# A change to a kernel

A Trainium2 kernel in raw Bass. Each change is traced through the code before it is run; then its result is given, and at the end why.

## The inputs

The reference program's inputs, by name, type and shape:

~~~text
L0_attn_hidden_states: float32 [1, 1024, 256]
L0_attn_ln1_w: float32 [256]
L0_attn_W_in: float32 [256, 770]
L0_attn_conv_w: float32 [4, 512]
L0_attn_conv_b: float32 [512]
L0_attn_dt_bias: float32 [2]
L0_attn_A_log: float32 [2]
L0_attn_D: float32 [2]
L0_attn_norm_w: float32 [256]
L0_attn_W_out: float32 [256, 256]
L0_attn_ln2_w: float32 [256]
L0_attn_w1: float32 [256, 1024]
L0_attn_w3: float32 [256, 1024]
L0_attn_w2: float32 [1024, 256]
L0_ffn_factors: float32 [8, 256, 256]
L0_ffn_bias: float32 [256]
L1_attn_W_Q: float32 [32, 256, 64]
L1_attn_W_K: float32 [8, 256, 64]
L1_attn_W_V: float32 [8, 256, 64]
L1_attn_W_O: float32 [8, 64, 256]
L1_ffn_gate_w: float32 [8, 256]
L1_ffn_w1: float32 [8, 704, 256]
L1_ffn_w3: float32 [8, 704, 256]
L1_ffn_w2: float32 [8, 256, 704]
~~~

## The kernel

This version passes the check below. Parts that the changes do not touch are left out, as marked.

~~~python
from contextlib import ExitStack
import numpy as np
import concourse.bass as bass
from concourse import mybir
F32 = mybir.dt.float32
F32R = mybir.dt.float32r
BF16 = mybir.dt.bfloat16
I32 = mybir.dt.int32
U32 = mybir.dt.uint32
ALU = mybir.AluOpType
ACT = mybir.ActivationFunctionType
AX_X = mybir.AxisListType.X
P = 128
T = 1024
TT = T // P
D = 256
KD = D // P
GT = 4
GROUPS = TT // GT
GW = GT * P
EPS = 1e-5
H_SSD = 2
N_IN = 770
CONV_BLOCKS = 4
TAPS = 4
FF = 1024
FB = FF // P
RANK = 8
HEADS = 8
DH = 64
QH = 32 // HEADS
QKV = HEADS * DH
QB = QKV // P
E = 8
I = 704
IH = I // 2
IB = (I + P - 1) // P
ILAST = I - (IB - 1) * P
TOP = 2
TILES_MAX = TOP * T // P + E - 1
SLOT_TILES = E * TT + 1
SLOT_W = D + 4
MASK = -1.0e30
C_LN1, C_NORM, C_LN2, C_CONVW, C_CONVB, C_DTB, C_ALOG, C_D = 0, 2, 4, 6, 22, 26, 28, 30
N_SMALL = 32
C_IDENT, C_LE, C_GT, C_LT, C_ONES, C_NEGS, C_NEGA, C_IOTA = 0, 128, 256, 384, 512, 640, 768, 896
C_TOKEN = C_IOTA + 24
N_CONST = C_TOKEN + TT + 1
def build(nc, x_in, small_in, const_in, w_in, w_out, f_w13, f_w2, factors, ffn_bias, wq, wk, wv, wo,
          gate, m_w1, m_w3, m_w2, m_w2t, out):
    slots_in = nc.dram_tensor("expert_in", [SLOT_TILES * P, SLOT_W], F32, kind="Internal").ap()
    with ExitStack() as ctx:
        def sb(name, cols, dt=F32):
            return ctx.enter_context(nc.sbuf_tensor(name, [P, cols], dt))
        def sem(name):
            return ctx.enter_context(nc.semaphore(name))
        def view(tensor, start, *dims):
            n = int(np.prod(dims))
            a = tensor[:, start:start + n]
            if len(dims) == 2:
                return a.rearrange("p (a b) -> p a b", a=dims[0])
            if len(dims) == 3:
                return a.rearrange("p (a b c) -> p a b c", a=dims[0], b=dims[1])
            return a
        def overlay(name, below, cols):
            with ExitStack() as scope:
                if below:
                    scope.enter_context(nc.sbuf_tensor(name + "_below", [P, below], F32))
# ... lines 69 to 74 stand in the diff
                 for name, below in (("qkv_w_hi", WQ_AT + KD * QKV), ("qkv_w_lo", FAC_AT + KD * D))]
        hT_lo = view(overlay("hT_lo", WQ_AT + QH * KD * QKV + KD * T, KD * T), 0, KD, T)
        A_AT = WQ_AT + QH * KD * QKV + 2 * KD * T
        ffn_a = [view(overlay(name, A_AT + i * FB * GW, FB * GW), 0, FB, GW) for i, name in enumerate(("ffn_a_hi", "ffn_a_lo"))]
        early = sb("early", 2 * E * KD * I)
        k_lo = view(overlay("k_lo", QB * T, QB * T), 0, QB, T)
        fw13_split = [view(overlay(name, below, 2 * KD * FF), 0, 2 * KD, FF)
                      for name, below in (("ffn_w_hi", E * IB * D - 2 * KD * FF), ("ffn_w_lo", 0))]
        fw2_split = [view(overlay(name, below, FB * D), 0, FB, D)
                     for name, below in (("ffn_w2_hi", 2 * KD * FF + FB * D), ("ffn_w2_lo", 2 * KD * FF))]
        mid = sb("mid", E * IB * D)
        at = 0
        win_sb = view(early, at, KD, N_IN); at += FAC_AT
        fac_sb = view(early, at, RANK, KD * D); at += RANK * KD * D
        wq_sb = view(early, at, QH, KD * QKV); at += QH * KD * QKV
        zs = view(early, at, KD, T); kv_at = at; at += KD * T
        yg = view(early, at, KD, T); at += KD * T
        xpad = view(early, at, CONV_BLOCKS, T + TAPS - 1)
        at += CONV_BLOCKS * (T + TAPS - 1)
        cv = view(early, at, CONV_BLOCKS, T)
        at += CONV_BLOCKS * T
        assert at <= 2 * E * KD * I
        mixed_w = view(early, FAC_AT, KD, D)
        ffn_act = [early[:, i * GW:(i + 1) * GW] for i in range(2)]
        qkv_src = [early[:, c:c + KD * QKV] for c in (WQ_AT, kv_at, kv_at + KD * QKV)]
        ew1 = view(early, 0, E, KD * I)
        ew3 = view(early, E * KD * I, E, KD * I)
        at = 0
        fw13 = mid[:, at:at + 2 * KD * FF].rearrange("p (w k n) -> p w k n", w=2, k=KD); at += 2 * KD * FF
        fw2 = view(mid, at, FB, D); at += FB * D
        wout_sb = view(mid, at, KD, D); at += KD * D
        tok = view(mid, at, 2, 2 * P); at += 4 * P
        ddx = view(mid, at, 2, H_SSD * P); at += 4 * P
        ramp = view(mid, at, 2, H_SSD * P); at += 4 * P
        decays = view(mid, at, 2, 4 * P); at += 8 * P
        mt = view(mid, at, 2, H_SSD * P); at += 4 * P
        ce = view(mid, at, 2, H_SSD * P); at += 4 * P
        sq = view(mid, at, 2, H_SSD * P); at += 4 * P
        state = view(mid, at, 2, H_SSD, P); at += 2 * H_SSD * P
        assert at <= E * IB * D
        qT = view(mid, 0, QB, T)
        v_sb = view(mid, 2 * QB * T, TT, QKV)
        ew2 = view(mid, 0, E, IB * D)
        q_split = view(overlay("q_split", 5120, HEADS * P), 0, HEADS, P)
        work = sb("work", 7 * 1024)
        wo_sb = view(work, 6144, QB, D)
        sgate = [view(work, 0, GW), view(work, GW, GW)]
        at = 0
        xs = view(work, at, 2, SLOT_W); at += 2 * SLOT_W
        eg = view(work, at, 2, IH); at += I
        ea = view(work, at, 2, I); at += 2 * I
        eaT = view(work, at, 2, IB, P); at += 2 * IB * P
        ey = view(work, at, 2, D); at += 2 * D
        assert at <= 7 * 1024
        cst = sb("cst", N_CONST)
        ident, le_m, gt_m, lt_m, ones = (cst[:, c:c + P] for c in (C_IDENT, C_LE, C_GT, C_LT, C_ONES))
        iota = cst[:, C_IOTA:C_IOTA + 24]
        small = sb("small", N_SMALL)
        bias_sb = sb("bias_sb", D)
        gate_t = sb("gate_sb", KD * E); gate_sb = view(gate_t, 0, KD, E)
        ident_b = sb("ident_b", P, BF16)
        neg_s = sb("neg_s", H_SSD * P, BF16)
        neg_a = sb("neg_a", P, BF16)
        stats_t = sb("stats", TT * 6); stats = view(stats_t, 0, TT, 6)
        mv_t = sb("mv", TT * 2); mv = view(mv_t, 0, TT, 2)
        veps = sb("veps", TT); rstd = sb("rstd", TT)
        veps2 = sb("veps2", TT); rstd2 = sb("rstd2", TT)
        mhalf = sb("mhalf", TT)
        idle_act = veps2
        pad = sb("pad", SLOT_W)
        dts_t = sb("dts", 10 * TT * H_SSD)
        dts = [view(dts_t, i * TT * H_SSD, TT, H_SSD) for i in range(10)]
        ea_log = sb("ea_log", H_SSD)
        dec_t = sb("dec", 2 * TT * H_SSD)
        dec = view(dec_t, 0, 2, TT, H_SSD)
        nmax = sb("nmax", TT * HEADS)
        psums = sb("psums", TT * HEADS)
        pinv = sb("pinv", TT * HEADS)
        rt_t = sb("rt", 8 * TT * E)
        prob_e, top_v, chosen = (view(rt_t, i * TT * E, TT, E) for i in range(3))
# ... lines 155 to 172 left out
        hT_hi = view(overlay("hT_hi", 2 * TT * D, KD * T), 0, KD, T)
# ... lines 174 to 181 left out
        zT = view(hT_t, 1024, QB, P)
# ... lines 183 to 185 left out
        split_t = sb("split", 4 * KD * I, F32R)
        split_w = [[view(split_t, (w * 2 + part) * KD * I, KD, I) for part in range(2)] for w in range(2)]
        xsT_t = sb("xsT", 4 * D, F32R)
        xsT = [[view(xsT_t, (2 * part + b) * D, KD, P) for b in range(2)] for part in range(2)]
        ps = ctx.enter_context(nc.psum_tensor("ps", [P, 8, 512], F32))
# ... lines 191 to 196 left out
        s_e13, s_e2 = sem("expert_w13_loaded"), sem("expert_w2_loaded")
# ... lines 198 to 219 left out
        s_qkv, s_qa, s_qd = sem("qkv"), sem("qkv_scalar"), sem("qkv_vector")
        s_qhi, s_qs = sem("q_hi"), sem("q_split")
        s_sc, s_max, s_pr, s_pt, s_pT, s_pv = (sem(n) for n in (
            "scores", "row_max", "exponentials", "probs_transposed", "pT", "attended"))
        s_pinv, s_pn = sem("sum_reciprocal"), sem("probs_normalised")
        s_zT, s_ao, s_x3 = sem("zT"), sem("attn_out"), sem("x3")
        s_rT, s_rTc, s_lg, s_lmax, s_lexp, s_chosen, s_cnt = (sem(n) for n in (
            "routed_transposed", "routed_T", "logits", "logit_max", "logit_exp", "chosen", "counts"))
        s_slots, s_scat, s_table, s_dest = sem("slots"), sem("scattered"), sem("tile_table"), sem("destinations")
        s_now, s_idle = sem("slot_tails_ready"), sem("pool_waited")
        s_xs = [sem(f"slot_tile_loaded{b}") for b in range(2)]
        s_ext, s_exT, s_eg, s_eu, s_esg, s_ea = (sem(n) for n in (
            "slot_tile_transposed", "slot_tile_T", "expert_gate", "expert_up", "expert_silu", "expert_act"))
        s_eat, s_eaa, s_ead, s_ey, s_eyc = (sem(n) for n in (
            "act_transposed", "act_T_scalar", "act_T_vector", "expert_y", "expert_y_copied"))
        s_eys = sem("expert_y_scattered")
        s_xhi, s_eid = sem("slot_tile_hi"), sem("tile_experts")
        s_hTlo, s_fwhi, s_fwlo = sem("feature_major_lo"), sem("ffn_w_hi"), sem("ffn_w_lo")
        s_ahi, s_alo, s_f2hi, s_f2lo = (sem(n) for n in ("ffn_act_hi", "ffn_act_lo", "ffn_w2_hi", "ffn_w2_lo"))
        s_pwhi, s_pwlo = sem("qkv_w_hi"), sem("qkv_w_lo")
        s_whi = [sem(f"expert_w{w}_hi") for w in (1, 3)]
        s_wlo = [sem(f"expert_w{w}_lo") for w in (1, 3)]
        s_out = sem("residual_stored")
        s_dve, s_act, s_pool = sem("vector_chain"), sem("scalar_chain"), sem("pool_chain")
        FILLS = GROUPS * 12
        W_PARTS = ((0, 0), (1, 0), (0, 1))
        PARTS = ((0, 0), (0, 1), (1, 0))
        def is_k(q):
            return 4 <= q % 12 < 8
        def scalar_fills(q):
            return sum(is_k(i) or i % 2 == 0 for i in range(q + 1))
        def vector_fills(q):
            return sum(is_k(i) or i % 2 == 1 for i in range(q + 1))
        def qv_dst(q):
            g, j = divmod(q, 12)
            if j < 4:
                return qT[:, j, g * GW:(g + 1) * GW], float(DH) ** -0.5
            return v_sb[:, g * GT + j - 8, :], 1.0
        def k_parts(q):
            g, j = divmod(q, 12)
            c = slice(g * GW, (g + 1) * GW)
            for h in range(2):
                half, other = slice(h * DH, (h + 1) * DH), slice((1 - h) * DH, (2 - h) * DH)
                n = 2 * (j - 4) + h
                yield half, k_hi[half, n, c], k_hi[other, n, c], k_lo[half, j - 4, c]
        block = ctx.enter_context(nc.Block())
        PH_MIX, PH_FFN, PH_FAC, PH_ATT, PH_MOE = range(5)
        NORMS = [(PH_MIX, 0), (PH_MIX, 1), (PH_FFN, 0), (PH_FFN, 1), (PH_FAC, 0), (PH_ATT, 0), (PH_FAC, 1), (PH_ATT, 1)]
        def norms_to(ph, g):
            return NORMS.index((ph, g)) + 1
        def mixer_bank(t):
            return ps[:, 3 + t // 2, (t % 2) * D:(t % 2 + 1) * D]
        def mixing_bank(t):
            at = (t % 2) * D
            return ps[:, 2 + t // 2 if t < GT else (t - GT) // 2, at:at + D]
        IN_FILLS = [(g, fb) for g in range(GROUPS) for fb in range(2, 6)] + [(g, fb) for g in range(GROUPS)
                                                                            for fb in range(2)]
        LAST = TILES_MAX - 1
        @block.sync
        def _(sp):
            xv = x_in.rearrange("(t p) d -> p t d", p=P)
            for g in range(GROUPS):
                sp.dma_start(x[:, g * GT:(g + 1) * GT, :], xv[:, g * GT:(g + 1) * GT, :]).then_inc(s_x[g], 16)
            sp.dma_start(win_sb, w_in.rearrange("(k p) n -> p k n", p=P)).then_inc(s_win, 16)
            sp.dma_start(wout_sb, w_out.rearrange("(k p) n -> p k n", p=P)).then_inc(s_mixw, 16)
            sp.dma_start(fac_sb, factors).then_inc(s_fac, 16)
            sp.dma_start(wq_sb, wq).then_inc(s_wq, 16)
            sp.dma_start(fw13, f_w13).then_inc(s_ffnw, 16)
            sp.dma_start(fw2, f_w2.rearrange("(f p) n -> p f n", p=P)).then_inc(s_ffnw, 16)
            sp.dma_start(bias_sb[:, :], ffn_bias).then_inc(s_gate, 16)
            sp.dma_start(gate_sb, gate).then_inc(s_gate, 16)
            sp.wait_ge(s_pad, 1)
            for e in range(E):
                sp.dma_start(slots_in[e * T:(e + 1) * T, :].rearrange("(t p) w -> p t w", p=P),
                             pad[:, :].unsqueeze(1).broadcast_to([P, TT, SLOT_W])).then_inc(s_padded, 16)
            sp.dma_start(slots_in[E * T:, :], pad[:, :]).then_inc(s_padded, 16)
            sp.wait_ge(s_r2, TT)
            for dst, w in zip(qkv_src[1:], (wk, wv)):
                sp.dma_start(dst, w.rearrange("p k n -> p (k n)")).then_inc(s_kv, 16)
            sp.wait_ge(s_x1, TT)
# ... lines 300 to 306 stand in the diff
                sp.dma_start(ew3[:, e], m_w3[:, e]).then_inc(s_e13, 16)
            sp.dma_start(out[T:, :], pad[:, 0:D]).then_inc(s_out, 16)
# ... lines 309 to 319 stand in the diff
            sp.wait_ge(s_pv, TT * HEADS // 2)
            for e in range(below_v, E):
                sp.dma_start(ew2[:, e, 0:(IB - 1) * D], m_w2[:, e]).then_inc(s_e2, 16)
            sp.dma_start(mid[0:ILAST, :].rearrange("p (e r) -> p e r", e=E)[:, :, (IB - 1) * D:],
                         m_w2t).then_inc(s_e2, 16)
            sp.wait_ge(s_x3, TT)
            sp.dma_start(out[(TT - 1) * P:T, :], x[:, TT - 1, :]).then_inc(s_out, 16)
            def load_slots(i, b):
                tile = nc.sync.value_load(region[0:1, bass.ds(i, 1)], min_val=0, max_val=SLOT_TILES - 1)
                sp.dma_start(xs[:, b], slots_in[bass.ts(tile, P), :]).then_inc(s_xs[b], 16)
            sp.wait_ge(s_table, 1)
            sp.wait_ge(s_scat, TOP * TT * 16)
            for b in range(2):
                load_slots(b, b)
            with sp.Fori(0, LAST // 2 - 1) as j:
                for b in range(2):
                    sp.wait_ge(s_ext, 2 * j + b + 1)
                    sp.wait_ge(s_dest, 2 * j + b + 1)
                    load_slots(2 * j + b + 2, b)
            sp.wait_ge(s_ext, LAST - 1)
            sp.wait_ge(s_dest, LAST - 1)
            load_slots(LAST, 0)
            sp.wait_ge(s_eys, 16 * TILES_MAX)
        @block.gpsimd
        def _(pool):
            n_pool = [0]
            def link(ins):
                n_pool[0] += 1
                ins.then_inc(s_pool, 1)
                pool.wait_ge(s_pool, n_pool[0])
            nc.gpsimd.memset(mhalf[:, :], -0.5).then_inc(s_pool0, 1)
            nc.gpsimd.memset(xpad[:, :, 0:TAPS - 1], 0.0).then_inc(s_pool0, 1)
            pool.wait_ge(s_pool0, 2)
            nc.gpsimd.memset(pad[:, 0:D], 0.0)
            nc.gpsimd.memset(pad[:, D + 1:D + 2], -1.0)
            nc.gpsimd.memset(pad[:, D + 2:], 0.0)
            def by_head(a):
                return a.rearrange("p (h l) -> p h l", h=H_SSD)
            def along(a):
                return a.unsqueeze(2).broadcast_to([P, H_SSD, P])
            def rstds(ph, g):
                pool.wait_ge(s_var, norms_to(ph, g))
                c = slice(g * GT, (g + 1) * GT)
                nc.gpsimd.tensor_tensor(rstd[:, c], veps[:, c], mhalf[:, c], ALU.pow).then_inc(s_rstd, 1)
                if ph == PH_MIX:
                    pool.wait_ge(s_var2, g + 1)
                    nc.gpsimd.tensor_tensor(rstd2[:, c], veps2[:, c], mhalf[:, c],
                                            ALU.pow).then_inc(s_rstd2, 1)
            for g in range(GROUPS):
                rstds(PH_MIX, g)
            pool.wait_ge(s_const, 16)
            nc.gpsimd.tensor_copy(pad[:, D:D + 1], cst[:, C_TOKEN + TT:C_TOKEN + TT + 1]).then_inc(s_pad, 1)
            pool.wait_ge(s_fac, 16)
            for r in range(1, RANK):
                link(nc.gpsimd.tensor_tensor(fac_sb[:, 0], fac_sb[:, 0], fac_sb[:, r], ALU.add))
            nc.gpsimd.tensor_scalar(fac_sb[:, 0], fac_sb[:, 0], float(1.0 / np.sqrt(RANK)), None,
                                    ALU.mult).then_inc(s_fsum, 1)
            for c in range(TT):
                b = c % 2
                if c == 0:
                    pool.wait_ge(s_dtv, 4)
                if c >= 2:
                    pool.wait_ge(s_front_seg, c - 1)
                nc.gpsimd.tensor_tensor(by_head(ramp[:, b]), le_m.unsqueeze(1).broadcast_to([P, H_SSD, P]),
                                        along(dts[1][:, c, :]), ALU.mult).then_inc(s_ramp, 1)
                if c == 0:
                    pool.wait_ge(s_dd, 1)
                pool.wait_ge(s_tok, c + 1)
                if c >= 2:
                    pool.wait_ge(s_y, c - 1)
                    pool.wait_ge(s_st, c - 1)
                if c < TT - 1:
                    nc.gpsimd.tensor_tensor(by_head(ddx[:, b]), tok[:, b, 0:P].unsqueeze(1).broadcast_to([P, H_SSD, P]),
                                            along(dts[2][:, c, :]), ALU.mult).then_inc(s_ddx, 1)
                if c > 0:
                    pool.wait_ge(s_exp, c + 1)
                    nc.gpsimd.tensor_tensor(by_head(ce[:, b]), cv[:, 2:4, c * P:(c + 1) * P],
                                            by_head(decays[:, b, 2 * P:]), ALU.mult).then_inc(s_ce, 1)
            pool.wait_ge(s_yv, 1)
            nc.gpsimd.tensor_tensor(rstd2[:, :], veps2[:, :], mhalf[:, :], ALU.pow).then_inc(s_yr, 1)
            rstds(PH_FFN, 0)
            pool.wait_ge(s_f2hi, 1)
            nc.gpsimd.tensor_tensor(fw2_split[1], fw2, fw2_split[0].bitcast(F32), ALU.subtract).then_inc(s_f2lo, 1)
            rstds(PH_FFN, 1)
            for t in range(TT):
                pool.wait_ge(s_r2, t + 1)
                nc.gpsimd.tensor_tensor(x[:, t, :], x[:, t, :], xn[:, t, :], ALU.add).then_inc(s_xr, 1)
            pool.wait_ge(s_wq, 16)
            for r in range(1, QH):
                ins = nc.gpsimd.tensor_tensor(wq_sb[:, 0], wq_sb[:, 0], wq_sb[:, r], ALU.add)
                if r < QH - 1:
                    link(ins)
            ins.then_inc(s_wqsum, 1)
            pool.wait_ge(s_gate, 32)
            for g in range(GROUPS):
                rstds(PH_FAC, g)
                for t in range(g * GT, (g + 1) * GT):
                    pool.wait_ge(s_hh, GT * (norms_to(PH_FAC, g) - 1) + t % GT + 1)
                    nc.gpsimd.tensor_tensor(x[:, t, :], x[:, t, :], bias_sb[:, :], ALU.add).then_inc(s_xb, 1)
                rstds(PH_ATT, g)
            def split_queries(m):
                i, pair = divmod(m, HEADS // 2)
# ... lines 422 to 431 stand in the diff
                                            q_split[half, 2 * pair + h, :].bitcast(F32), ALU.subtract).then_inc(s_qs, 1)
# ... lines 433 to 440 stand in the diff
                if i + 1 < TT:
                    for pair in range(2):
                        split_queries((i + 1) * HEADS // 2 + pair)
                if i >= 2:
                    t = i - 2
                    pool.wait_ge(s_slots, t + 1)
                    for k in range(TOP):
                        nc.gpsimd.indirect_dma_start(
                            out=slots_in, out_offset=bass.IndirectOffsetOnAxis(ap=slot_i[:, t, k:k + 1], axis=0),
                            in_=slot_rows[:, t, :], in_offset=None).then_inc(s_scat, 16)
                if 1 <= i <= TT:
                    t = i - 1
                    pool.wait_ge(s_var, GROUPS * PH_MOE + t + 1)
                    nc.gpsimd.tensor_tensor(rstd[:, t:t + 1], veps[:, t:t + 1], mhalf[:, t:t + 1],
                                            ALU.pow).then_inc(s_rstd, 1)
                    pool.wait_ge(s_rstd, GROUPS * PH_MOE + t + 1)
                if i + 1 < TT:
                    if i >= 2:
                        pool.wait_ge(s_scat, (i - 1) * TOP * 16)
                    for pair in range(2, 4):
                        split_queries((i + 1) * HEADS // 2 + pair)
            def return_rows(i, b, first=False):
                pool.wait_ge(s_eyc, i + 1)
                if not first:
                    pool.wait_ge(s_eys, 16 * i)
                    pool.wait_ge(s_idle, i)
                nc.gpsimd.tensor_tensor(rstd2[:, 0:1], mhalf[:, 0:1], mhalf[:, 0:1], ALU.mult).then_inc(s_idle, 1)
                nc.gpsimd.indirect_dma_start(
                    out=out, out_offset=bass.IndirectOffsetOnAxis(ap=dest_now[:, b:b + 1], axis=0),
                    in_=ey[:, b], in_offset=None, compute_op=ALU.add).then_inc(s_eys, 16)
            pool.wait_ge(s_out, (TT + 1) * 16)
            return_rows(0, 0, first=True)
            return_rows(1, 1)
            with pool.Fori(1, LAST // 2) as j:
                for b in range(2):
                    return_rows(2 * j + b, b)
            return_rows(LAST, 0)
        @block.scalar
        def _(act):
            n_act = [0]
            def link(ins):
                n_act[0] += 1
                ins.then_inc(s_act, 1)
                act.wait_ge(s_act, n_act[0])
            def feature_major(ph, g, scale_col=None):
                act.wait_ge(s_tr, norms_to(ph, g))
                for k in range(KD):
                    dst = (hT_hi if ph in (PH_FFN, PH_ATT) else hT)[:, k, g * GW:(g + 1) * GW]
                    if scale_col is None:
                        last = nc.scalar.copy(dst, ps[:, k, :])
                    else:
                        last = nc.scalar.activation(dst, ps[:, k, :], ACT.Copy,
                                                    scale=small[:, scale_col + k:scale_col + k + 1])
                last.then_inc(s_hT, 1)
            act.dma_start(cst[:, 0:P], const_in[:, 0:P]).then_inc(s_ident, 16)
            act.dma_start(small[:, :], small_in).then_inc(s_small, 16)
            act.dma_start(cst[:, P:], const_in[:, P:]).then_inc(s_const, 16)
            act.wait_ge(s_pool0, 2)
            nc.scalar.activation(psums[:, 0:1], mhalf[:, 0:1], ACT.Copy)
            act.wait_ge(s_small, 16)
            feature_major(PH_MIX, 0, C_LN1)
            feature_major(PH_MIX, 1, C_LN1)
            def projected(q):
                g, fb = IN_FILLS[q]
                act.wait_ge(s_proj, q + 1)
                bank = ps[:, 2 + q % 4, :]
                if fb < 2:
                    last = nc.scalar.activation(zs[:, fb, g * GW:(g + 1) * GW], bank, ACT.Silu)
                else:
                    c = fb - 2
                    nc.scalar.copy(xpad[:, c, TAPS - 1 + g * GW:TAPS - 1 + (g + 1) * GW], bank)
                    last = nc.scalar.activation(
                        cv[:, c, g * GW:(g + 1) * GW], bank, ACT.Identity,
                        scale=small[:, C_CONVW + 4 * c + 3:C_CONVW + 4 * c + 4],
                        bias=small[:, C_CONVB + c:C_CONVB + c + 1])
                last.then_inc(s_evac, 1)
            def convolved(g):
                for c in range(CONV_BLOCKS):
                    act.wait_ge(s_conv, g * 12 + 8 + c + 1)
                    a = cv[:, c, g * GW:(g + 1) * GW]
# ... lines 521 to 558 left out
            for f in range(FB):
                c = slice(f * P, (f + 1) * P)
# ... lines 561 to 586 left out
            for q in range(FILLS):
# ... lines 588 to 591 left out
                if is_k(q):
                    act.wait_ge(s_qkv, q + 1)
                    for half, hi, hi_other, lo in k_parts(q):
                        nc.scalar.copy(hi, ps[half, 2 + q % 6, :])
                        last = nc.scalar.copy(hi_other, ps[half, 2 + q % 6, :])
                    last.then_inc(s_qa, 1)
                elif q % 2 == 0:
                    act.wait_ge(s_qkv, q + 1)
                    dst, scale = qv_dst(q)
                    nc.scalar.activation(dst, ps[:, 2 + q % 6, :], ACT.Copy, scale=scale).then_inc(s_qa, 1)
# ... lines 602 to 655 left out
            def weights_hi(e, w):
                nc.scalar.copy(split_w[w][0].rearrange("p k n -> p (k n)").unsqueeze(1),
                               (ew1, ew3)[w][:, bass.ds(e, 1), :]).then_inc(s_whi[w], 1)
# ... lines 659 to 675 left out
            act.wait_ge(s_e13, 2 * E * 16)
# ... lines 677 to 702 left out
        def _(dve):
# ... lines 704 to 709 left out
            def variances(ph, src, g, given=0):
# ... lines 711 to 722 left out
                c = slice(g * GT, (g + 1) * GT)
# ... lines 724 to 743 left out
            for g in range(GROUPS):
                c = slice(g * GT, (g + 1) * GT)
# ... lines 746 to 845 left out
            def feature_major_lo(ph, g):
                dve.wait_ge(s_hT, norms_to(ph, g))
                c = slice(g * GW, (g + 1) * GW)
# ... lines 849 to 856 left out
            def ffn_w_lo(f):
                dve.wait_ge(s_fwhi, f + 1)
                c = slice(f * P, (f + 1) * P)
# ... lines 860 to 924 left out
            for q in range(FILLS):
# ... lines 926 to 932 left out
                if is_k(q):
                    dve.wait_ge(s_qa, scalar_fills(q))
                    for half, hi, hi_other, lo in k_parts(q):
                        last = V.tensor_tensor(lo, ps[half, 2 + q % 6, :], hi.bitcast(F32), ALU.subtract)
                    last.then_inc(s_qd, 1)
                elif q % 2:
                    dve.wait_ge(s_qkv, q + 1)
                    dst, scale = qv_dst(q)
                    V.tensor_scalar(dst, ps[:, 2 + q % 6, :], scale, None, ALU.mult).then_inc(s_qd, 1)
# ... lines 942 to 1047 left out
            def weights_lo(i, w, e):
                dve.wait_ge(s_whi[w], i + 1)
                hi, lo = (a.rearrange("p k n -> p (k n)").unsqueeze(1) for a in split_w[w])
                V.tensor_tensor(lo, (ew1, ew3)[w][:, bass.ds(e, 1), :], hi.bitcast(F32),
# ... lines 1052 to 1095 left out
        def _(pe):
            mm = nc.tensor.matmul
# ... lines 1098 to 1115 left out
            for q, (g, fb) in enumerate(IN_FILLS):
                if q < 2 * CONV_BLOCKS and q % CONV_BLOCKS == 0:
                    pe.wait_ge(s_hT, g + 1)
                if q == CONV_BLOCKS:
                    for t in range(TT):
                        for k in range(KD):
                            last = mm(ps[:, 6, 64 + H_SSD * t:64 + H_SSD * (t + 1)], hT[:, k, t * P:(t + 1) * P],
# ... lines 1123 to 1126 left out
                for k in range(KD):
                    last = mm(ps[:, 2 + q % 4, :], win_sb[:, k, fb * P:(fb + 1) * P],
# ... lines 1129 to 1132 left out
            mm(ps[:, 6, 0:16], gt_m, da, start=True, stop=True)
            mm(ps[:, 6, 16:32], ones, da, start=True, stop=True).then_inc(s_decp, 1)
            def front(c):
                cols = slice(c * P, (c + 1) * P)
# ... lines 1137 to 1150 left out
                mm(ps[:, 2, 0:2 * P], gt_m, rmp, start=True, stop=False)
                mm(ps[:, 2, 0:2 * P], ident_b[:, :], neg_s[:, :], start=False, stop=True)
                mm(ps[:, 2, 2 * P:4 * P], ones, rmp, start=True, stop=True).then_inc(s_front_seg, 1)
                if c >= 1:
                    pe.wait_ge(s_mt, c)
                mm(ps[:, 1, 0:2 * P], cv[:, 1, cols], cv[:, 2:4, cols], start=True, stop=True).then_inc(s_front_g, 1)
            def back(c):
# ... lines 1158 to 1160 left out
                if c < TT - 1:
                    pe.wait_ge(s_ddx, c + 1)
                    mm(ps[:, 5, 0:2 * P], tok[:, b, P:2 * P], ddx[:, b], start=True, stop=True).then_inc(s_st, 1)
# ... lines 1164 to 1166 left out
                last = mm(ps[:, 3 + b, 0:2 * P], tok[:, b, 0:P], mt[:, b], start=True, stop=(c == 0))
                if c:
                    pe.wait_ge(s_ce, c)
                    for h in range(H_SSD):
                        last = mm(ps[:, 3 + b, h * P:(h + 1) * P], state[:, b, h], ce[:, b, h * P:(h + 1) * P],
                                  start=False, stop=(h == 1))
                last.then_inc(s_y, 1)
            def square_sum(c):
                pe.wait_ge(s_sq, c + 1)
                for h in range(H_SSD):
                    last = mm(ps[:, 7, c:c + 1], sq[:, c % 2, h * P:(h + 1) * P], ones[:, 0:1],
# ... lines 1178 to 1188 left out
            for t in range(TT):
                for k in range(KD):
                    last = mm(mixer_bank(t), yg[:, k, t * P:(t + 1) * P], wout_sb[:, k, :],
# ... lines 1192 to 1194 left out
            def mixing(g):
                pe.wait_ge(s_fsum, 1)
                pe.wait_ge(s_hT, norms_to(PH_FAC, g))
                for t in range(g * GT, (g + 1) * GT):
                    for k in range(KD):
                        last = mm(mixing_bank(t), hT[:, k, t * P:(t + 1) * P], mixed_w[:, k, :],
                                  start=(k == 0), stop=(k == KD - 1))
                    last.then_inc(s_mx, 1)
            pe.wait_ge(s_ffnw, 32)
            pe.wait_ge(s_r2, TT)
            for g in range(GROUPS):
                pe.wait_ge(s_hT, norms_to(PH_FFN, g))
                for f in range(FB):
                    q = g * FB + f
                    if q >= 2:
                        pe.wait_ge(s_fa, q - 1)
                    pe.wait_ge(s_fwlo, f + 1)
                    for w in range(2):
                        for part, (pw, ph) in enumerate(W_PARTS):
                            if f == 0 and ph:
                                pe.wait_ge(s_hTlo, g + 1)
                            for k in range(KD):
                                last = mm(ps[:, 2 + 2 * w + q % 2, :],
                                          fw13_split[pw][:, w * KD + k, f * P:(f + 1) * P],
                                          hT_split[ph][:, k, g * GW:(g + 1) * GW],
                                          start=(part == 0 and k == 0), stop=(part == 2 and k == KD - 1))
                    last.then_inc(s_gu, 1)
                transposes(*((PH_FFN, 1) if g == 0 else (PH_FAC, 0)))
                for t in range(g * GT, (g + 1) * GT):
                    if t == TT - 2:
                        mixing(0)
                    if t >= 2:
                        pe.wait_ge(s_x1, t - 1)
                    if t % GT == 0:
                        pe.wait_ge(s_ahi, (g + 1) * FB)
                        pe.wait_ge(s_f2lo, 1)
                    for part, (pw, pa) in enumerate(W_PARTS):
                        if t % GT == 0 and pa:
                            pe.wait_ge(s_alo, (g + 1) * FB)
                        for f in range(FB):
                            last = mm(ps[:, 6 + t % 2, 0:D], ffn_a[pa][:, f, (t % GT) * P:(t % GT + 1) * P],
                                      fw2_split[pw][:, f, :], start=(part == 0 and f == 0),
                                      stop=(part == 2 and f == FB - 1))
                    last.then_inc(s_fo, 1)
            transposes(PH_ATT, 0)
            pe.wait_ge(s_pwlo, 3)
            for q in range(GROUPS * 12):
                g, j = divmod(q, 12)
                if q == 1:
                    transposes(PH_FAC, 1)
                if q == 3:
                    mixing(1)
                if q == 9:
                    transposes(PH_ATT, 1)
                if j == 0:
                    pe.wait_ge(s_hT, norms_to(PH_ATT, g))
                if q == 0:
                    pe.wait_ge(s_x2, GT)
                if q == 4:
                    pe.wait_ge(s_x1, TT)
                if q >= 6:
                    if is_k(q - 6) or q % 2:
                        pe.wait_ge(s_qd, vector_fills(q - 6))
                    else:
                        pe.wait_ge(s_qa, scalar_fills(q - 6))
                bank = ps[:, 2 + q % 6, :]
                for part, (pw, ph) in enumerate(W_PARTS):
                    if j == 0 and ph:
                        pe.wait_ge(s_hTlo, GROUPS + g + 1)
                    for k in range(KD):
                        ends = dict(start=(part == 0 and k == 0), stop=(part == 2 and k == KD - 1))
                        if j < 8:
                            at = k * QKV + (j % 4) * P
                            last = mm(bank, qkv_w[pw][:, j // 4, at:at + P], hT_split[ph][:, k, g * GW:(g + 1) * GW],
                                      **ends)
                        else:
                            t = g * GT + j - 8
                            last = mm(bank, hT_split[ph][:, k, t * P:(t + 1) * P],
                                      qkv_w[pw][:, 2, k * QKV:(k + 1) * QKV], **ends)
                last.then_inc(s_qkv, 1)
            pe.wait_ge(s_qa, scalar_fills(FILLS - GT - 1))
# ... lines 1276 to 1282 stand in the diff
                for a in range(i // 4 + 1):
# ... lines 1284 to 1290 stand in the diff
                   start=False, stop=True).then_inc(s_sc, 1)
            def probs_transposed(u):
                i, n = divmod(u, HEADS)
                pe.wait_ge(s_pn, u + 1)
                if u >= 1:
                    pe.wait_ge(s_pT, u)
                for j in range(i + 1):
                    last = nc.tensor.transpose(ps[:, 4 + j // 4, (j % 4) * P:(j % 4 + 1) * P],
                                               probs[u % 4][:, j * P:(j + 1) * P], ident)
                last.then_inc(s_pt, 1)
            def attended(m):
                i, pair = divmod(m, HEADS // 2)
                pe.wait_ge(s_pT, 2 * m + 2)
                if pair == 0 and i >= 2:
                    pe.wait_ge(s_slots, i - 1)
                for j in range(i + 1):
                    for h in range(2):
                        n = 2 * pair + h
                        last = mm(ps[h * DH:(h + 1) * DH, 6 + i % 2, pair * P:(pair + 1) * P],
                                  v_sb[:, j, n * DH:(n + 1) * DH], pT[(2 * m + h) % 4][:, j * P:(j + 1) * P],
                                  start=(j == 0), stop=(j == i))
                last.then_inc(s_pv, 1)
            def attention_out(i):
                pe.wait_ge(s_zT, i + 1)
                for c in range(QB):
                    last = mm(ps[:, 6 + i % 2, 0:D], zT[:, c, :], wo_sb[:, c, :], start=(c == 0), stop=(c == QB - 1))
                last.then_inc(s_ao, 1)
            pe.wait_ge(s_wo, 16)
            def route_transposed(i):
                pe.wait_ge(s_hh, TT * PH_MOE + i + 1)
                for k in range(KD):
                    last = nc.tensor.transpose(ps[:, 6 + i % 2, k * P:(k + 1) * P], hh[:, i, k * P:(k + 1) * P], ident)
                last.then_inc(s_rT, 1)
            def route_logits(i):
                pe.wait_ge(s_rTc, i + 1)
                for k in range(KD):
                    last = mm(ps[:, 6 + i % 2, D:D + E], routed_T[:, i % 2, k * P:(k + 1) * P], gate_sb[:, k, :],
                              start=(k == 0), stop=(k == KD - 1))
                last.then_inc(s_lg, 1)
            def route_counts(i):
                pe.wait_ge(s_chosen, i + 1)
                mm(ps[:, 6 + i % 2, D + E:D + 2 * E], lt_m, chosen[:, i, :], start=True, stop=True)
                mm(ps[:, 6 + i % 2, D + 2 * E:D + 3 * E], ones, chosen[:, i, :], start=True, stop=True).then_inc(s_cnt, 1)
            pe.wait_ge(s_gate, 32)
            for u in range((TT + 1) * HEADS + 5):
                if u < TT * HEADS:
                    scores(u)
                if u == 3:
                    pe.wait_ge(s_qa, scalar_fills(FILLS - 1))
                    pe.wait_ge(s_qd, vector_fills(FILLS - 1))
                if 3 <= u < TT * HEADS + 3:
                    probs_transposed(u - 3)
                if HEADS <= u < (TT + 1) * HEADS and u % HEADS == 5:
                    attention_out(u // HEADS - 1)
                if HEADS <= u < (TT + 1) * HEADS and u % HEADS == 7:
                    route_transposed(u // HEADS - 1)
                if u >= 2 * HEADS and u % HEADS == 0:
                    route_logits(u // HEADS - 2)
                if u >= 2 * HEADS and u % HEADS == 4:
                    route_counts(u // HEADS - 2)
                if 4 <= u < TT * HEADS + 4 and u % 2:
                    attended((u - 4) // 2)
            def expert_x(i, b):
                pe.wait_ge(s_xs[b], 8 * (i - b) + 16)
                for k in range(KD):
                    last = nc.tensor.transpose(ps[:, 7, k * P:(k + 1) * P], xs[:, b, k * P:(k + 1) * P], ident)
                last.then_inc(s_ext, 1)
            def expert_up(i, b):
                pe.wait_ge(s_exT, i + 1)
                for w, done in enumerate((s_eg, s_eu)):
                    pe.wait_ge(s_wlo[w], i + 1)
                    for a in range(2):
                        for k in range(KD):
                            for px, pw in PARTS:
                                last = mm(ps[:, 2 * w + a, 0:IH], xsT[px][b][:, k, :],
                                          split_w[w][pw][:, k, a * IH:(a + 1) * IH],
                                          start=(k == 0 and px == pw), stop=(k == KD - 1 and px == 1))
                    last.then_inc(done, 1)
            def expert_aT(i, b):
                pe.wait_ge(s_ea, i + 1)
                for c in range(IB):
                    w = min(P, I - c * P)
# ... lines 1373 to 1375 left out
            def expert_down(i, b, first=False):
# ... lines 1377 to 1382 left out
                for c in range(IB):
                    w = min(P, I - c * P)
                    last = mm(ps[:, 6, 0:D], eaT[0:w, b, c, :], we[0:w, c, :], start=(c == 0), stop=(c == IB - 1))
                last.then_inc(s_ey, 1)
            pe.wait_ge(s_e13, 2 * E * 16)
# ... lines 1388 to 1423 left out
def kernel(**inputs):
# ... lines 1425 to 1437 left out
    heads_q = a["L1_attn_W_Q"].reshape(HEADS, QH, KD, P, DH).transpose(3, 1, 2, 0, 4).reshape(P, QH, KD * QKV)
    def heads(w):
        return w.reshape(HEADS, KD, P, DH).transpose(2, 1, 0, 3).reshape(P, KD, QKV)
    def expert_up(w):
        return w.transpose(2, 0, 1).reshape(KD, P, E, I).transpose(1, 2, 0, 3).reshape(P, E, KD * I)
    w2 = a["L1_ffn_w2"].transpose(0, 2, 1)
    full = (IB - 1) * P
    data = {
# ... lines 1446 to 1460 left out
        "m_w3": expert_up(a["L1_ffn_w3"]),
# ... lines 1462 to 1474 left out
~~~

## The check

Each version is built for the chip and then run in the instruction-level simulator with its race detector on. The run must end, and the outputs must be finite and agree with the reference within bounds. A version can fail by a data race, a semaphore race, a deadlock, NaN or inf, wrong values, a read of memory that it has not written, or a refusal by the build. The simulator fills memory that was never written with NaN and refuses most reads of bytes that still belong to an earlier tile.

## Change 1, to the kernel above

~~~diff
--- before.py
+++ after.py
@@ -69,6 +69,8 @@
                 return scope.enter_context(nc.sbuf_tensor(name, [P, cols], F32R))
         K_AT = 2 * E * KD * I - HEADS * T
         k_hi = view(overlay("k_hi", K_AT, HEADS * T), 0, HEADS, T)
+        QA_AT = K_AT - HEADS * P
+        q_hi_alone = view(overlay("q_hi_alone", QA_AT, HEADS * P), 0, HEADS, P)
         FAC_AT = -(-KD * N_IN // 8) * 8
         WQ_AT = FAC_AT + RANK * KD * D
         qkv_w = [view(overlay(name, below, 3 * KD * QKV), 0, 3, KD * QKV)
@@ -300,7 +302,8 @@
             sp.dma_start(wo_sb, wo.rearrange("(c p) n -> p c n", p=P)).then_inc(s_wo, 16)
             sp.wait_ge(s_qa, scalar_fills(FILLS - 1))
             sp.wait_ge(s_qd, vector_fills(FILLS - 1))
-            early_w3 = (K_AT - E * KD * I) // (KD * I)
+            early_w3 = (QA_AT - E * KD * I) // (KD * I)
+            below_k = -(-(K_AT - E * KD * I) // (KD * I))
             for e in range(E):
                 sp.dma_start(ew1[:, e], m_w1[:, e]).then_inc(s_e13, 16)
             for e in range(early_w3):
@@ -309,11 +312,13 @@
             for t in range(TT - 1):
                 sp.wait_ge(s_x3, t + 1)
                 sp.dma_start(out[t * P:(t + 1) * P, :], x[:, t, :]).then_inc(s_out, 16)
-            for e in range(early_w3, E):
+            for e in range(below_k, E):
                 heads_over = -(-(E * KD * I + (e + 1) * KD * I - K_AT) // T)
                 sp.wait_ge(s_sc, (TT - 1) * HEADS + min(heads_over, HEADS))
                 sp.dma_start(ew3[:, e], m_w3[:, e]).then_inc(s_e13, 16)
             sp.wait_ge(s_sc, TT * HEADS)
+            for e in range(early_w3, below_k):
+                sp.dma_start(ew3[:, e], m_w3[:, e]).then_inc(s_e13, 16)
             below_v = 2 * QB * T // (IB * D)
             for e in range(below_v):
                 sp.dma_start(ew2[:, e, 0:(IB - 1) * D], m_w2[:, e]).then_inc(s_e2, 16)
@@ -422,10 +427,14 @@
                 if m >= HEADS // 2:
                     pool.wait_ge(s_sc, 2 * (m - HEADS // 2) + 2)
                 for h in range(2):
+                    nc.gpsimd.tensor_scalar(q_hi_alone[:, 2 * pair + h, :], qT[:, pair, i * P:(i + 1) * P],
+                                            (le_m, gt_m)[h][:, DH - 1:DH], None, ALU.mult).then_inc(s_qhi, 1)
+                pool.wait_ge(s_qhi, 4 * m + 2)
+                for h in range(2):
                     half, other = slice(h * DH, (h + 1) * DH), slice((1 - h) * DH, (2 - h) * DH)
                     nc.gpsimd.tensor_copy(q_split[half, 2 * pair + h, :],
                                           qT[half, pair, i * P:(i + 1) * P]).then_inc(s_qhi, 1)
-                pool.wait_ge(s_qhi, 2 * m + 2)
+                pool.wait_ge(s_qhi, 4 * m + 4)
                 for h in range(2):
                     half, other = slice(h * DH, (h + 1) * DH), slice((1 - h) * DH, (2 - h) * DH)
                     nc.gpsimd.tensor_tensor(q_split[other, 2 * pair + h, :], qT[half, pair, i * P:(i + 1) * P],
@@ -433,8 +442,8 @@
                     pool.wait_ge(s_qs, 2 * m + h + 1)
             pool.wait_ge(s_padded, (E + 1) * 16)
             pool.wait_ge(s_rstd, GROUPS * PH_MOE)
-            pool.wait_ge(s_qa, scalar_fills(QB - 1))
-            pool.wait_ge(s_qd, vector_fills(QB - 1))
+            pool.wait_ge(s_qa, scalar_fills(FILLS - 1))
+            pool.wait_ge(s_qd, vector_fills(FILLS - 1))
             for m in range(HEADS // 2):
                 split_queries(m)
             for i in range(TT + 2):
@@ -1276,7 +1285,6 @@
             pe.wait_ge(s_qd, vector_fills(FILLS - GT - 1))
             def scores(u):
                 i, n = divmod(u, HEADS)
-                half = slice(64 * (n % 2), 64 * (n % 2) + 64)
                 if u >= 2:
                     pe.wait_ge(s_pr, u - 1)
                 pe.wait_ge(s_qs, 2 * (u // 2) + 2)
@@ -1284,7 +1292,7 @@
                     w = min((i + 1) * P - a * 512, 512)
                     mm(ps[:, 2 * (u % 2) + a, 0:w], q_split[:, n, :], k_hi[:, n, a * 512:a * 512 + w],
                        start=True, stop=False)
-                    mm(ps[:, 2 * (u % 2) + a, 0:w], q_split[half, n, :], k_lo[half, n // 2, a * 512:a * 512 + w],
+                    mm(ps[:, 2 * (u % 2) + a, 0:w], q_hi_alone[:, n, :], k_lo[:, n // 2, a * 512:a * 512 + w],
                        start=False, stop=(a < i // 4))
                 c = (i % 4) * P
                 mm(ps[:, 2 * (u % 2) + i // 4, c:c + P], ident_b[:, :], neg_a[:, :],
~~~

### Trace

1. The hunks in order.
 - Allocation: `QA_AT` and `q_hi_alone`, an F32R overlay of HEADS*P words laid under `early`.
 - Sync prologue: `early_w3` now comes from `QA_AT`; `below_k` is new.
 - Sync w3 loads: the loop starts at `below_k`, and the tiles from `early_w3` to `below_k` move after the wait on all scores; `s_e13`.
 - Pool `split_queries`: two masked `tensor_scalar` writes per pair and new `s_qhi` targets.
 - Pool preamble: the `s_qa`/`s_qd` waits go from QB-1 to FILLS-1.
 - PE `scores`: `half` is dropped, and the second matmul uses all 128 partitions of `q_hi_alone` and `k_lo`.

2. Addresses in words of `early`. KD*I = 1408, so `early` has 22528 and w3 starts at 11264. K_AT = 22528 - 8192 = 14336, and QA_AT = 13312. The new tile is 13312..14336. FAC_AT = 1544 and WQ_AT = 5640. wq is 5640..9736, zs ends at 11784, yg is 11784..13832, xpad is 13832..17940. hT_lo starts at 5640+4096+2048 = 11784 and ends at 13832. ffn_a starts at 13832. The weight splits are 6664..9736 and 2056..5128. The new tile therefore shares words with yg, xpad, hT_lo and ffn_a_hi. It does not touch k_hi. The overlay adds no space, since its scope closes before `early` is allocated; 13312*4 bytes is a multiple of 32.

3. Can the first write to `q_hi_alone` hit hT_lo while the QKV matmuls still read it? The pool first waits `s_qa >= scalar_fills(FILLS - 1)` and `s_qd >= vector_fills(FILLS - 1)`. FILLS is 24. Fill 23 is odd and not a k fill, so Vector waits `s_qkv` at 24 before its increment. Matmuls complete in program order, as the Trainium skill's TensorE page states, so every hT_lo read is over. The FFN matmuls reading ffn_a precede them on the same queue, and yg and xpad belong to the mixer before that. The writers of hT_lo are behind `s_hTlo`, on which PE waited. The old QB-1 target would not have covered this; the moved wait does.

4. Does the later wait make a cycle? For the fills PE needs, among others, rstds, `s_hT`, `s_hTlo`, `s_pwlo`, `s_x1` and `s_x2`. The pool has already issued both groups of `rstds(PH_FAC, g)`, the bias adds and `rstds(PH_ATT, g)` before it blocks. PE issues all 24 fills before `scores(0)`; from fill 6 on its bank reuse waits only on fills q-6. The printed ACT and Vector branches wait on `s_qkv` and `s_qa`, not on split queries. Lines 588 to 591 and 926 to 932 are left out. In the printed part the dependence runs one way, fills to pool to scores.

5. Semaphore `s_qhi`. For m=0 two masked writes give 2, wait 2; two copies give 4, wait 4. For m=1: 6, then 8. For m=31: 126, then 128. All printed increments are on the pool, and each batch starts after the previous total was waited for, so no other increments can meet a target. The `tensor_tensor` ops on `s_qs` are issued after the wait 4m+4, so `s_qs` at 2m+2 carries the masked writes too. PE waits `s_qs >= 2*(u//2)+2`, that is m = u//2: for u=0 target 2, for u=63 target 64. Heads 2*pair and 2*pair+1 are both written by then.

6. Rewriting `q_hi_alone` for the next row block. For m=4 (i=1, pair 0) the pool waits `s_sc >= 2`: scores 0 and 1 are finished, the only readers of heads 0 and 1 in block 0. For m=31 the target is 56: scores 54 and 55, heads 6 and 7 of block 6. `s_sc` sits on the last matmul of each score, after both kinds of read. The single buffer is protected.

7. Is the mask the right way round? The constants are filled outside the printed lines, but their use fixes them: `mm(..., gt_m, rmp)` with ramp = `le_m` times `dts[1]` yields sums over s < p <= l, so le[p, l] is p <= l and gt[p, s] is p > s. Column DH-1 = 63 gives ones on partitions 0..63 for h=0 and on 64..127 for h=1. `half` for h is the same range. The product with 1.0 is exact before conversion to F32R, so the high part should equal that of the copy in `q_split`.

8. The wider contraction. `k_parts` writes `k_lo[half, j - 4, c]` for both h with n = 2*(j-4)+h, so plane n//2 is filled on all 128 partitions. PE waits `vector_fills(19)`, which includes the last k fill (j=7 of g=1, q=19). The other head's half is finite and meets zeros, so no NaN enters and the sum is unchanged. Both operands are F32R, K=128, at most 512 output columns; the accumulation start and stop are unchanged. No remaining printed line of `scores` uses `half`.

9. The pool instruction: SBUF F32 input, F32 [P,1] scalar from `cst`, F32R SBUF output, same partitions, no PSUM. `pool.wait_ge(s_const, 16)` came earlier. qT for all blocks is complete after the widened wait. The masked write and the following copy write different tiles, so nothing is missing between them.

10. The w3 loads. `early_w3` = 2048//1408 = 1, and `below_k` = ceil(3072/1408) = 3. Tile 0 is 11264..12672, below 13312; it overlaps hT_lo but follows the all-fills waits. Tiles 1 (12672..14080) and 2 (14080..15488) overlap the new tile, and tile 2 also k_hi head 0 and part of 1; both wait for `s_sc >= 64`. Tile 3 ends at 16896: 2560 words into k_hi, three heads, wait 59. Tile 7 needs 8, wait 64. None from 3 upward touches `q_hi_alone`. The pool's writes are ordered before `s_sc` 64 through `s_qs` and PE.

11. Could an expert weight be skipped or counted twice? w3 has 1 + 5 + 2 = 8 loads and w1 has 8: 16 loads, 256 increments, matching `2 * E * 16`. The printed readers wait only for that full total, so the changed order does not matter. Sync waits for `s_sc` 64 with no printed dependence of scores on these loads.

12. Could an unprinted tile live in 13312..14336 during attention? Tile 1 of w3 was formerly loaded there up to 14080 before attention ended, and the printed views of `early` place no attention data there.

13. Weighing. No fault was found. The riskiest access is the first masked write over hT_lo; the wait on `vector_fills(FILLS - 1)` closes it. Next is the load of w3 tiles 1 and 2, closed by `sp.wait_ge(s_sc, TT * HEADS)`. Residual doubt lies in the left-out lines of the fill loops and in the builder's view of a masked F32R write. The forecast is a pass.

Verdict before the run: it passes the check (chance of passing: 90 in 100).

### Result

The version passed the check. It also gave the right result on a Trainium2 chip.

## Why change 1 passed

A near version failed with a data race:

~~~text
RaceCondition: Serialization hazard (Pool instruction with Q7 core 4 reading SBUF partitions 64-79 then Pool instruction with Q7 core 0 reading SBUF partitions 64-79): the earlier instruction is Pool instruction #74 and engine Pool is only synchronized with Pool instructions through #72 when the current instruction issues; two Q7 cores both reading, or both writing, the same 16 SBUF partitions at the same time can corrupt data and hang the Pool engine (seen on trn2 hardware). Make the Pool engine wait for the earlier instruction's completion before it issues the current one.
Earlier instruction:
[cut]
~~~

From that version to this one:

~~~diff
--- before.py
+++ after.py
@@ -304,5 +304,5 @@
             sp.wait_ge(s_qd, vector_fills(FILLS - 1))
             early_w3 = (QA_AT - E * KD * I) // (KD * I)
-            below_k = (K_AT - E * KD * I) // (KD * I)
+            below_k = -(-(K_AT - E * KD * I) // (KD * I))
             for e in range(E):
                 sp.dma_start(ew1[:, e], m_w1[:, e]).then_inc(s_e13, 16)
@@ -428,9 +428,11 @@
                     pool.wait_ge(s_sc, 2 * (m - HEADS // 2) + 2)
                 for h in range(2):
+                    nc.gpsimd.tensor_scalar(q_hi_alone[:, 2 * pair + h, :], qT[:, pair, i * P:(i + 1) * P],
+                                            (le_m, gt_m)[h][:, DH - 1:DH], None, ALU.mult).then_inc(s_qhi, 1)
+                pool.wait_ge(s_qhi, 4 * m + 2)
+                for h in range(2):
                     half, other = slice(h * DH, (h + 1) * DH), slice((1 - h) * DH, (2 - h) * DH)
                     nc.gpsimd.tensor_copy(q_split[half, 2 * pair + h, :],
                                           qT[half, pair, i * P:(i + 1) * P]).then_inc(s_qhi, 1)
-                    nc.gpsimd.tensor_scalar(q_hi_alone[:, 2 * pair + h, :], qT[:, pair, i * P:(i + 1) * P],
-                                            (le_m, gt_m)[h][:, DH - 1:DH], None, ALU.mult).then_inc(s_qhi, 1)
                 pool.wait_ge(s_qhi, 4 * m + 4)
                 for h in range(2):
~~~

The easiest place to break is on the Pool queue in `split_queries`. The new `tensor_scalar` takes `qT[:, pair, ...]` from partition 0, so Q7 core 4 reads partitions 64-79. The `tensor_copy` for h=1 takes `qT[half, pair, ...]` from partition 64, so core 0 reads those same partitions. The message gives the deciding rule: two cores both reading, or both writing, the same 16 partitions at once can corrupt data and hang Pool. The GPSIMD page says that consecutive Pool instructions are no barrier between cores, but names only stale reads after writes.

Here both masked writes come first, each starting at partition 0, so each partition keeps its core. `pool.wait_ge(s_qhi, 4 * m + 2)` finishes them. The two copies then cover 0-63 and 64-127, which are disjoint, and `4 * m + 4` closes them before the subtractions. Each subtraction is followed by its own `s_qs` wait.

The near version issued copy, masked write, copy, masked write with no wait inside. Its message, core 4 then core 0 on partitions 64-79, with #74 not yet waited for, likely names the h=0 masked write and the h=1 copy. The kernel before the change had only the two disjoint copies there.

The trace in hindsight. The forecast was right, but the trace never tested the core overlap that the near version failed on. Step 5 recounted the deciding wait, 2 for m=0 and 126 for m=31, only as semaphore arithmetic.

Step 9 is false: "write different tiles, so nothing is missing between them". The masked write and the h=1 copy both read `qT` on partitions 64-127 through different Q7 cores, so a wait between them is required, and `4 * m + 2` supplies it.

Step 4 partly rested on left-out lines of the fill loops, and step 7 inferred the mask contents from their use. The passing run settles both doubts for this version: it ended and its values agreed.

To carry over. When a full-height Pool instruction is added beside one whose operand starts at partition 64, map each operand's partitions to Q7 cores from its own start, for shared reads as well as writes, and look for a completion wait between any two that put different cores on the same 16 partitions.
